# A change to a kernel

A Trainium2 kernel in raw Bass. Each change is traced through the code before it is run; then its result is given, and at the end why.

## The inputs

From the reference program:

~~~python
kernel_name = 'mk_cond_seq_d2_seqx_r2_79ede9'
~~~

The reference program's inputs, by name, type and shape:

~~~text
x: float32 [64, 128, 512]
cond_2048: float32 [64, 1024]
mask_BxSx1_fk1: float32 [64, 128, 1]
mask_BxS_ff1: float32 [64, 128]
L0_cond_ln_w: float32 [512]
L0_cond_ln_b: float32 [512]
L0_cond_Wq: float32 [512, 512]
L0_cond_bq: float32 [512]
L0_cond_Wk: float32 [512, 512]
L0_cond_bk: float32 [512]
L0_cond_Wv: float32 [512, 512]
L0_cond_bv: float32 [512]
L0_cond_W_emb: float32 [1024, 1024]
L0_cond_b_emb: float32 [1024]
L0_cond_ln2_w: float32 [512]
L0_cond_ln2_b: float32 [512]
L0_cond_W_out: float32 [512, 512]
L0_cond_b_out: float32 [512]
L1_cond_norm_w: float32 [512]
L1_cond_norm_b: float32 [512]
L1_cond_q_w: float32 [512, 512]
L1_cond_q_b: float32 [512]
L1_cond_k_w: float32 [512, 512]
L1_cond_k_b: float32 [512]
L1_cond_v_w: float32 [512, 512]
L1_cond_v_b: float32 [512]
L1_cond_emb_w: float32 [1024, 1024]
L1_cond_emb_b: float32 [1024]
L1_cond_sb_norm_w: float32 [512]
L1_cond_sb_norm_b: float32 [512]
L1_cond_out_w: float32 [512, 512]
L1_cond_out_b: float32 [512]
~~~

## The kernel

This version passes the check below. Parts that the changes do not touch are left out, as marked.

~~~python
# ... lines 1 to 4 stand in the diff
F32R = mybir.dt.float32r
ALU = mybir.AluOpType
ACT = mybir.ActivationFunctionType
AX_X = mybir.AxisListType.X
P = 128
PAIR = 2
RING = 3
RB = 64
BIG = -1000000.0
EPS = 1e-5
ROW_MASK = 96
ROW_SHIFT = 98
K_SCORE = 98
K_SHIFTED = 99
def seq(per, pair, k):
    return pair * per + k
def f32(ap):
    return ap.bitcast(F32)
def build(nc, T, out):
    x_d, cond_d = T["x"], T["cond_2048"]
    B, S, D = x_d.shape
    TE = cond_d.shape[1]
    NP = B // PAIR
    C = D // P
    H0, H1 = 8, 16
    HC = H1 // C
    D0, D1 = D // H0, D // H1
# ... lines 32 to 36 left out
    with root:
        def sem(name):
            return root.enter_context(nc.semaphore(name))
        def sb(ctx, name, shape, dt=F32):
            return ctx.enter_context(nc.sbuf_tensor(name, shape, dt))
        ps = [root.enter_context(nc.psum_tensor(f"bank{i}", [P, 512], F32)) for i in range(8)]
        w_hi = sb(root, "w_hi", [P, 4, C, D], F32R)
        w_lo = sb(root, "w_lo", [P, 4, C, D], F32R)
        ident = sb(root, "ident", [P, P])
        ones = sb(root, "ones", [RB, P], F32R)
        bias_rows = sb(root, "bias_rows", [RB, 3, D], F32R)
# ... lines 48 to 67 left out
        setup_common(nc, T, sem, sb, ps, ident, ones, half_gain, half_shift, vec, vec_rows, n_vec, vcol,
                     mask_col, mask_hi, mask_lo, mask_d, eps, neg_half, B, D, C, KE)
        with ExitStack() as ctx:
            key_bias = sb(ctx, "key_bias", [P, D], F32R)
            mask_rows = sb(ctx, "mask_rows", [P, B * P], F32R)
            setup_weights(nc, 0, [("L0_cond_Wq", "L0_cond_bq"), ("L0_cond_Wk", "L0_cond_bk"),
                                  ("L0_cond_Wv", "L0_cond_bv"), ("L0_cond_W_out", "L0_cond_b_out")],
                          "L0_cond_ln_w", "L0_cond_ln_b", T, sem, sb, ps, w_hi, w_lo, bias_rows, vec, vec_rows,
                          vcol, D, C, key_bias=key_bias)
            layer0(nc, ctx, sem, sb, ps, x_d, x1_d, w_hi, w_lo, ident, ones, bias_rows, key_bias, mask_rows,
                   half_gain, half_shift, mask_col, mask_hi, mask_lo, eps, neg_half, B, NP, D, C, H0, D0)
        with ExitStack() as ctx:
            qk_bias = sb(ctx, "qk_bias", [P, 2, C])
            setup_weights(nc, 1, [("L1_cond_q_w", "L1_cond_q_b"), ("L1_cond_k_w", "L1_cond_k_b"),
                                  ("L1_cond_v_w", "L1_cond_v_b"), ("L1_cond_out_w", "L1_cond_out_b")],
                          "L1_cond_norm_w", "L1_cond_norm_b", T, sem, sb, ps, w_hi, w_lo, bias_rows, vec, vec_rows,
                          vcol, D, C, qk_bias=qk_bias)
            layer1(nc, ctx, sem, sb, ps, x1_d, out, w_hi, w_lo, ident, ones, bias_rows, qk_bias,
                   half_gain, half_shift, mask_col, mask_d, eps, neg_half, B, NP, D, C, HC, H1, D1)
def setup_common(nc, T, sem, sb, ps, ident, ones, half_gain, half_shift, vec, vec_rows, n_vec, vcol,
                 mask_col, mask_hi, mask_lo, mask_d, eps, neg_half, B, D, C, KE):
    with ExitStack() as ctx:
# ... lines 90 to 118 left out
        def _(sp):
# ... lines 120 to 128 left out
        def _(pool):
# ... lines 130 to 135 left out
            nc.gpsimd.memset(f32(ones[:]), 1.0).then_inc(consts_ready, 1)
        @block.scalar
        def _(act):
            act.wait_ge(small_in, 16 * len(loads))
            nc.scalar.activation(cond_tanh[:], cond[:], ACT.Tanh, scale=0.5).then_inc(tanh_ready, 1)
# ... lines 141 to 148 left out
        def _(dve):
            dve.wait_ge(small_in, 16 * len(loads))
            nc.vector.tensor_scalar(cond_half[:], cond[:], 0.5, None, ALU.mult).then_inc(cond_step, 1)
            nc.vector.tensor_scalar(mask_term[:], mask_in[:], -1.0, 1.0, ALU.mult, ALU.add).then_inc(mask_step, 1)
            dve.wait_ge(mask_step, 1)
            nc.vector.tensor_scalar(mask_term[:], mask_term[:], BIG, None, ALU.mult).then_inc(mask_step, 1)
# ... lines 155 to 167 left out
            nc.vector.scalar_tensor_tensor(cond_silu[:], cond_tanh[:], 1.0, cond_half[:], ALU.add,
                                           ALU.mult).then_inc(cond_step, 1)
            dve.wait_ge(vec_ready, 1)
            for n, pre in enumerate((("L0_cond_b_emb", "L0_cond_ln2_w", "L0_cond_ln2_b"),
# ... lines 172 to 174 left out
                for c in range(C):
                    nc.vector.tensor_scalar(one_scale[:, n, c, :], ps[4 + n][:, c * B:(c + 1) * B], vcol(be, c),
                                            1.0, ALU.add, ALU.add)
                    last = nc.vector.tensor_scalar(shift[:, n, c, :], ps[4 + n][:, (C + c) * B:(C + c + 1) * B],
                                                   vcol(be, C + c), None, ALU.add)
                last.then_inc(emb_step, 1)
                dve.wait_ge(emb_step, 3 * n + 1)
                for c in range(C):
                    nc.vector.tensor_scalar(half_gain[:, n, c, :], one_scale[:, n, c, :], vcol(gw, c), 0.5,
                                            ALU.mult, ALU.mult)
                    last = nc.vector.scalar_tensor_tensor(shift[:, n, c, :], one_scale[:, n, c, :], vcol(gb, c),
                                                          shift[:, n, c, :], ALU.mult, ALU.add)
                last.then_inc(emb_step, 1)
                dve.wait_ge(emb_step, 3 * n + 2)
                nc.vector.tensor_scalar(half_shift[:, n], shift[:, n], 0.5, None, ALU.mult).then_inc(emb_step, 1)
        @block.tensor
        def _(pe):
# ... lines 192 to 210 left out
def setup_weights(nc, layer, mats, lnw, lnb, T, sem, sb, ps, w_hi, w_lo, bias_rows, vec, vec_rows, vcol, D, C,
                  key_bias=None, qk_bias=None):
    with ExitStack() as ctx:
        raw = [sb(ctx, f"raw{layer}_{n}", [P, C, D]) for n in range(4)]
        bias_in = sb(ctx, f"bias_in{layer}", [1, 4, D])
        bias_f = sb(ctx, f"bias_f{layer}", [1, 4, D])
        raw_in = [sem(f"raw_in{layer}_{n}") for n in range(4)]
# ... lines 218 to 226 left out
        def _(sp):
# ... lines 228 to 232 left out
        def _(pool):
            nc.gpsimd.memset(f32(bias_rows[:]), 0.0).then_inc(cleared, 1)
# ... lines 235 to 240 left out
        def _(pe):
# ... lines 242 to 254 left out
        def _(act):
            for n in range(4):
                act.wait_ge(folded, n + 1)
                nc.scalar.activation(w_hi[:, n], raw[n][:], ACT.Copy).then_inc(split, 1)
        @block.vector
        def _(dve):
            dve.wait_ge(bias_loaded, 64)
            dve.wait_ge(cleared, 3 if key_bias is not None else 1)
            done = 0
            for n in range(4):
                dve.wait_ge(raw_in[n], 16)
                if qk_bias is not None and n < 2:
                    dve.wait_ge(bias_ps, n + 1)
                    r = vec_rows[mats[n][1]][0]
                    nc.vector.tensor_tensor(qk_bias[:, n, :], ps[n][:, 0:C], vec[:, r:r + C], ALU.add)
                else:
                    if n < 3:
                        dve.wait_ge(bias_ps, n + 1)
                        nc.vector.tensor_tensor(bias_f[:, n, :], ps[n][0:1, :], bias_in[:, n, :],
                                                ALU.add).then_inc(bias_step, 1)
                    else:
                        nc.vector.tensor_copy(bias_f[:, n, :], bias_in[:, n, :]).then_inc(bias_step, 1)
                    hi, lo = ((key_bias[0:1, :], key_bias[32:33, :]) if n == 1 else
                              (bias_rows[0:1, rows_of[n], :], bias_rows[32:33, rows_of[n], :]))
                    done += 1
                    dve.wait_ge(bias_step, done)
                    nc.vector.tensor_copy(hi, bias_f[:, n, :]).then_inc(bias_step, 1)
                    done += 1
                    dve.wait_ge(bias_step, done)
                    nc.vector.tensor_tensor(lo, bias_f[:, n, :], f32(hi), ALU.subtract)
                for c in range(C):
                    if n < 3:
                        last = nc.vector.tensor_scalar(raw[n][:, c, :], raw[n][:, c, :], vcol(lnw, c), None, ALU.mult)
                if n < 3:
                    last.then_inc(folded, 1)
                else:
                    nc.vector.tensor_copy(raw[n][:], raw[n][:]).then_inc(folded, 1)
                dve.wait_ge(split, n + 1)
                nc.vector.tensor_tensor(w_lo[:, n], raw[n][:], f32(w_hi[:, n]), ALU.subtract)
def project_rows(nc, w_hi, w_lo, m, a_hi, a_lo, b, bank, C, ones, bias):
    yield nc.tensor.matmul(bank[:, :], ones[:], bias, start=True, stop=False)
    for c in range(C):
        yield nc.tensor.matmul(bank[:, :], a_hi[:, c, b, :], w_hi[:, m, c, :], start=False, stop=False)
        yield nc.tensor.matmul(bank[:, :], a_lo[:, c, b, :], w_hi[:, m, c, :], start=False, stop=False)
        yield nc.tensor.matmul(bank[:, :], a_hi[:, c, b, :], w_lo[:, m, c, :], start=False, stop=(c == C - 1))
def project_features(nc, w_hi, w_lo, m, f, a_hi, a_lo, dst, C, first):
    fs = slice(f * P, (f + 1) * P)
    for c in range(C):
        nc.tensor.matmul(dst, w_hi[:, m, c, fs], a_hi[:, c], start=(first and c == 0), stop=False)
        nc.tensor.matmul(dst, w_hi[:, m, c, fs], a_lo[:, c], start=False, stop=False)
        last = nc.tensor.matmul(dst, w_lo[:, m, c, fs], a_hi[:, c], start=False, stop=(c == C - 1))
    return last
def run(steps):
    last = None
# ... lines 309 to 314 stand in the diff
        body(i, False, True, False)
    body(NP - 2, False, False, False)
    body(NP - 1, False, False, True)
def layer0(nc, ctx, sem, sb, ps, x_d, x1_d, w_hi, w_lo, ident, ones, bias_rows, key_bias, mask_rows,
           half_gain, half_shift, mask_col, mask_hi, mask_lo, eps, neg_half, B, NP, D, C, H, DH):
    Q, K, V, O = range(4)
    BQ, BV, BO = range(3)
    HB = 2
    DV = P + 1
    DY = P + HB
    xr = sb(ctx, "xr", [P, RING, PAIR, D])
    xn = sb(ctx, "xn", [P, PAIR, D])
    xT_hi = sb(ctx, "xT_hi", [P, C, PAIR, P], F32R)
    xT_lo = sb(ctx, "xT_lo", [P, C, PAIR, P], F32R)
    k_neg = sb(ctx, "k_neg", [P, C, PAIR])
    k_exp = sb(ctx, "k_exp", [P, C, PAIR, P])
    q_max = sb(ctx, "q_max", [P, PAIR, H])
    q_exp = sb(ctx, "q_exp", [P, PAIR, D])
    qT = sb(ctx, "qT", [P, PAIR, C, P])
    k_rows = sb(ctx, "k_rows", [P, PAIR, C, P])
    v = sb(ctx, "v", [P, PAIR, C, DV])
    k_sum = sb(ctx, "k_sum", [P, PAIR, C])
    q_sum = sb(ctx, "q_sum", [P, PAIR, H])
    att = sb(ctx, "att", [P, PAIR, C, DY])
    z = sb(ctx, "z", [P, PAIR, D])
    g = sb(ctx, "g", [P, PAIR, C, P])
# ... lines 341 to 353 left out
    gains = sb(ctx, "gains", [P, 2, C, PAIR])
    mask_now = sb(ctx, "mask_now", [P, PAIR])
    seen = sb(ctx, "seen", [P, 1])
    s = {n: sem("l0_" + n) for n in (
        "preset", "rows_preset", "rows_in", "masks", "x_in", "stats", "var", "var_eps", "rstd", "xn", "xT_ps", "xT_hi", "xT_lo",
        "kT_ps", "k_neg", "k_exp", "q_ps", "q_max", "q_less", "q_exp", "v_ps", "v", "q_tr", "k_tr", "qT", "k_rows",
        "att_ps", "k_sum", "att", "y_ps", "q_sum", "y", "y_stats", "y_var", "y_var_eps", "y_rstd", "z", "z_ps", "gains",
        "g", "tanh", "silu", "h_hi", "h_lo", "o_ps", "x1", "stored")}
    block = ctx.enter_context(nc.Block())
    @block.sync
    def _(sp):
# ... lines 365 to 368 left out
        def load(pair, slot):
            sp.dma_start(xr[:, slot], x_d[bass.ds(pair * PAIR, PAIR)].rearrange("b t d -> t b d")).then_inc(s["x_in"], 16)
# ... lines 371 to 386 left out
    def _(pool):
        nc.gpsimd.memset(f32(mask_rows[:]), 1.0).then_inc(s["rows_preset"], 1)
        def inverse_root(n, var, e, to, var_eps_sem, rstd_sem, pair):
            nc.gpsimd.tensor_tensor(e[:], var[:, :, 1], eps[:], ALU.add).then_inc(var_eps_sem, 1)
            pool.wait_ge(var_eps_sem, seq(1, pair, 1))
            nc.gpsimd.tensor_tensor(to[:], e[:], neg_half[:], ALU.pow).then_inc(rstd_sem, 1)
        def end(prev):
            pool.wait_ge(s["y_var"], seq(1, prev, 1))
            inverse_root(0, mv_y, ve_y, rstd_y, s["y_var_eps"], s["y_rstd"], prev)
            nc.gpsimd.tensor_copy(gains[:, 0], half_gain[:, 0, :, bass.ds(prev * PAIR, PAIR)])
            nc.gpsimd.tensor_copy(gains[:, 1], half_shift[:, 0, :, bass.ds(prev * PAIR, PAIR)]).then_inc(s["gains"], 1)
        def norm(pair):
            pool.wait_ge(s["var"], seq(1, pair, 1))
            inverse_root(1, mv, ve, rstd, s["var_eps"], s["rstd"], pair)
# ... lines 401 to 417 left out
    def _(dve):
# ... lines 419 to 423 left out
        def row_stats(pair, slot):
            dve.wait_ge(s["x_in"], seq(16, pair, 16) if not isinstance(pair, int) or pair > 0 else 32)
            for b in range(PAIR):
                nc.vector.bn_stats(stats[:, b], xr[:, slot, b]).then_inc(s["stats"], 1)
            dve.wait_ge(s["stats"], seq(PAIR, pair, PAIR))
# ... lines 429 to 432 left out
        def norm(pair, slot):
            dve.wait_ge(s["rstd"], seq(1, pair, 1))
            for b in range(PAIR):
                nc.vector.tensor_scalar(xn[:, b], xr[:, slot, b], mv[:, b, 0:1], rstd[:, b:b + 1], ALU.subtract,
                                        ALU.mult).then_inc(s["xn"], 1)
        def x_low(pair, banks):
            for b in range(PAIR):
                dve.wait_ge(s["xT_hi"], seq(PAIR, pair, b + 1))
                nc.vector.tensor_tensor(xT_lo[:, :, b, :], banks[b][:, :].rearrange("p (c t) -> p c t", c=C),
                                        f32(xT_hi[:, :, b, :]), ALU.subtract).then_inc(s["xT_lo"], 1)
        def end_norm(prev):
            dve.wait_ge(s["y_rstd"], seq(1, prev, 1))
            for b in range(PAIR):
                nc.vector.tensor_scalar(z[:, b], z[:, b], mv_y[:, b, 0:1], rstd_y[:, b:b + 1], ALU.subtract,
                                        ALU.mult).then_inc(s["z"], 1)
        def end_gate(prev):
            dve.wait_ge(s["gains"], seq(1, prev, 1))
            for b in range(PAIR):
                dve.wait_ge(s["z_ps"], seq(PAIR, prev, b + 1))
                for c in range(C):
                    last = nc.vector.tensor_scalar(g[:, b, c, :], ps[6 + b][:, c * P:(c + 1) * P],
                                                   gains[:, 0, c, b:b + 1], gains[:, 1, c, b:b + 1], ALU.mult, ALU.add)
                last.then_inc(s["g"], 1)
            for b in range(PAIR):
                dve.wait_ge(s["tanh"], seq(PAIR, prev, b + 1))
                nc.vector.scalar_tensor_tensor(hs[:, b], th[:, b], 1.0, g[:, b], ALU.add,
                                               ALU.mult).then_inc(s["silu"], 1)
        def end_add(prev, slot):
            if isinstance(prev, int) and prev > 0:
                dve.wait_ge(s["stored"], seq(16 * PAIR, prev - 1, 16 * PAIR))
            for b in range(PAIR):
                dve.wait_ge(s["o_ps"], seq(PAIR, prev, b + 1))
                nc.vector.tensor_tensor(x1[:, b], ps[b][:, :], xr[:, slot, b], ALU.add).then_inc(s["x1"], 1)
# ... lines 466 to 471 left out
        def query_shift(i, b):
            q3 = ps[2 + b][:, :].rearrange("p (h d) -> p h d", h=H)
# ... lines 474 to 476 left out
            nc.vector.tensor_tensor(q_exp[:, b].rearrange("p (h d) -> p h d", h=H), q3,
                                    q_max[:, b].unsqueeze(2).broadcast_to([P, H, DH]),
# ... lines 479 to 484 left out
        def weights_of(i):
            for b in range(PAIR):
                banks = ((0, 1), (6, 7))[b]
                dve.wait_ge(s["att_ps"], seq(PAIR, i, b + 1))
                for j in range(2):
                    a = ps[banks[j]][:, 0:2 * DV].rearrange("p (c d) -> p c d", c=2)
# ... lines 491 to 493 left out
                for j in range(2):
                    a = ps[banks[j]][:, 0:2 * DV].rearrange("p (c d) -> p c d", c=2)
                    for r in range(2):
                        rows, cols = slice(64 * r, 64 * r + 64), slice(64 * r, 64 * r + 64)
                        last = nc.vector.tensor_tensor(
                            att[rows, b, 2 * j:2 * j + 2, cols], a[rows, :, cols],
                            k_sum[rows, b, 2 * j:2 * j + 2].unsqueeze(2).broadcast_to([64, 2, 64]), ALU.mult)
                last.then_inc(s["att"], 1)
        def outputs(i):
            for b in range(PAIR):
                banks = ((4, 5), (2, 3))[b]
                dve.wait_ge(s["y_ps"], seq(PAIR, i, b + 1))
                for j in range(2):
                    a = ps[banks[j]][:, 0:2 * DY].rearrange("p (c d) -> p c d", c=2)
# ... lines 508 to 511 left out
                for j in range(2):
                    a = ps[banks[j]][:, 0:2 * DY].rearrange("p (c d) -> p c d", c=2)
                    for c in range(2):
                        last = nc.vector.tensor_tensor(
# ... lines 516 to 518 left out
                            ALU.mult)
# ... lines 520 to 530 left out
        def body(i, first, more, last):
# ... lines 532 to 538 left out
            if not first:
                end_gate(i - 1)
# ... lines 541 to 548 left out
            outputs(i)
        bodies(dve, NP, body)
        end_norm(NP - 1)
        end_gate(NP - 1)
        end_add(NP - 1, (NP - 1) % RING)
    @block.scalar
    def _(act):
        def x_high(pair, banks):
            for b in range(PAIR):
                act.wait_ge(s["xT_ps"], seq(PAIR, pair, b + 1))
                nc.scalar.activation(xT_hi[:, :, b, :], banks[b][:, :].rearrange("p (c t) -> p c t", c=C),
                                     ACT.Copy).then_inc(s["xT_hi"], 1)
        def key_exps(i):
            for j in range(2):
                act.wait_ge(s["k_neg"], seq(2, i, j + 1))
                for c in (2 * j, 2 * j + 1):
                    for b in range(PAIR):
                        at = (c - 2 * j) * PAIR * P + b * P
                        last = nc.scalar.activation(k_exp[:, c, b, :], ps[j][:, at:at + P], ACT.Exp,
                                                    bias=k_neg[:, c, b:b + 1])
# ... lines 569 to 573 left out
        def tanhs(prev):
            for b in range(PAIR):
                act.wait_ge(s["g"], seq(PAIR, prev, b + 1))
                nc.scalar.activation(th[:, b], g[:, b], ACT.Tanh).then_inc(s["tanh"], 1)
        def h_high(prev):
            for b in range(PAIR):
                act.wait_ge(s["silu"], seq(PAIR, prev, b + 1))
                nc.scalar.activation(h_hi[:, :, b, :], hs[:, b], ACT.Copy).then_inc(s["h_hi"], 1)
        def values(i, b):
            act.wait_ge(s["v_ps"], seq(PAIR, i, b + 1))
            nc.scalar.activation(v[:, b, :, 0:P], ps[4 + b][:, :].rearrange("p (c d) -> p c d", c=C), ACT.Copy,
                                 scale=mask_now[:, b:b + 1]).then_inc(s["v"], 1)
# ... lines 586 to 592 left out
        def body(i, first, more, last):
# ... lines 594 to 600 left out
            values(i, 0)
            if not first:
                h_high(i - 1)
            values(i, 1)
# ... lines 605 to 609 left out
        h_high(NP - 1)
    @block.tensor
    def _(pe):
        pe.wait_ge(s["preset"], 2)
        pe.wait_ge(s["rows_in"], 32)
        def x_transposed(pair):
            for b in range(PAIR):
                pe.wait_ge(s["xn"], seq(PAIR, pair, b + 1))
                for c in range(C):
                    last = nc.tensor.transpose(ps[2 + b][:, c * P:(c + 1) * P], xn[:, b, c * P:(c + 1) * P], ident[:])
                last.then_inc(s["xT_ps"], 1)
        def z_transposed(prev):
            for b in range(PAIR):
# ... lines 623 to 625 left out
                last.then_inc(s["z_ps"], 1)
        def out_rows(prev):
            for b in range(PAIR):
                pe.wait_ge(s["h_lo"], seq(PAIR, prev, b + 1))
                run(project_rows(nc, w_hi, w_lo, O, h_hi, h_lo, b, ps[b], C, ones,
                                 bias_rows[:, BO, :])).then_inc(s["o_ps"], 1)
        x_transposed(0)
        def body(i, first, more, last):
            pe.wait_ge(s["xT_lo"], seq(PAIR, i, PAIR))
            for f in range(C):
# ... lines 636 to 638 left out
                done = project_features(nc, w_hi, w_lo, K, f, xT_hi, xT_lo, dst, C, False)
                if f % 2:
                    done.then_inc(s["kT_ps"], 1)
            if not first:
                pe.wait_ge(s["y"], seq(PAIR, i - 1, PAIR))
            for b in range(PAIR):
                run(project_rows(nc, w_hi, w_lo, Q, xT_hi, xT_lo, b, ps[2 + b], C, ones,
                                 bias_rows[:, BQ, :])).then_inc(s["q_ps"], 1)
            if not first:
                z_transposed(i - 1)
            for b in range(PAIR):
                run(project_rows(nc, w_hi, w_lo, V, xT_hi, xT_lo, b, ps[4 + b], C, ones,
                                 bias_rows[:, BV, :])).then_inc(s["v_ps"], 1)
            pe.wait_ge(s["k_exp"], seq(2, i, 2))
            if not first:
                out_rows(i - 1)
            for b in range(PAIR):
                pe.wait_ge(s["q_exp"], seq(PAIR, i, b + 1))
                pe.wait_ge(s["v"], seq(PAIR, i, b + 1 if b == 0 else PAIR))
                for c in range(C):
                    done = nc.tensor.transpose(ps[(6, 4)[b]][:, c * P:(c + 1) * P], q_exp[:, b, c * P:(c + 1) * P],
                                               ident[:])
                done.then_inc(s["q_tr"], 1)
                for c in range(C):
                    done = nc.tensor.transpose(ps[(7, 5)[b]][:, c * P:(c + 1) * P], k_exp[:, c, b, :], ident[:])
                done.then_inc(s["k_tr"], 1)
            if not last:
                x_transposed(i + 1)
            for b in range(PAIR):
                banks = ((0, 1), (6, 7))[b]
# ... lines 669 to 672 left out
                for c in range(C):
                    done = nc.tensor.matmul(ps[banks[c // 2]][:, (c % 2) * DV:(c % 2 + 1) * DV], k_rows[:, b, c, :],
                                            v[:, b, c, :], start=True, stop=True)
                done.then_inc(s["att_ps"], 1)
            if not last:
                pe.wait_ge(s["xT_lo"], seq(PAIR, i + 1, PAIR))
            for b in range(PAIR):
                banks = ((4, 5), (2, 3))[b]
                pe.wait_ge(s["att"], seq(PAIR, i, b + 1))
                for c in range(C):
                    done = nc.tensor.matmul(ps[banks[c // 2]][:, (c % 2) * DY:(c % 2 + 1) * DY], qT[:, b, c, :],
                                            att[:, b, c, :], start=True, stop=True)
                done.then_inc(s["y_ps"], 1)
        bodies(pe, NP, body)
        z_transposed(NP - 1)
        out_rows(NP - 1)
def layer1(nc, ctx, sem, sb, ps, x1_d, out, w_hi, w_lo, ident, ones, bias_rows, qk_bias,
           half_gain, half_shift, mask_col, mask_d, eps, neg_half, B, NP, D, C, HC, H, DH):
    Q, K, V, O = range(4)
    BV, BO = 1, 2
    DV = DH + 1
    HB = 512 // P
    HY = H // 2
    xr = sb(ctx, "xr1", [P, RING, PAIR, D])
    xn = sb(ctx, "xn1", [P, PAIR, D])
    xT_hi = sb(ctx, "xT_hi1", [P, C, PAIR, P], F32R)
    xT_lo = sb(ctx, "xT_lo1", [P, C, PAIR, P], F32R)
# ... lines 700 to 703 left out
    v = sb(ctx, "v1", [P, PAIR, H, DV])
    top = sb(ctx, "top", [P, PAIR, H])
    top_T = sb(ctx, "top_T", [H, PAIR, P], F32R)
    prob = sb(ctx, "prob", [P, PAIR, H, P])
    p_sum = sb(ctx, "p_sum", [P, PAIR, H])
    z = sb(ctx, "z1", [P, PAIR, D])
    g = sb(ctx, "g1", [P, PAIR, C, P])
    th = sb(ctx, "th1", [P, PAIR, C, P])
    hs = sb(ctx, "hs1", [P, PAIR, C, P])
    h_hi = sb(ctx, "h_hi1", [P, C, PAIR, P], F32R)
    h_lo = sb(ctx, "h_lo1", [P, C, PAIR, P], F32R)
    y_out = sb(ctx, "y_out", [P, PAIR, D])
    stats = sb(ctx, "stats1", [P, PAIR, 6])
    stats_y = sb(ctx, "stats_y1", [P, PAIR, 6])
    mv = sb(ctx, "mv1", [P, PAIR, 2])
    mv_y = sb(ctx, "mv_y1", [P, PAIR, 2])
    ve = sb(ctx, "ve1", [P, PAIR])
    ve_y = sb(ctx, "ve_y1", [P, PAIR])
    rstd = sb(ctx, "rstd1", [P, PAIR])
    rstd_y = sb(ctx, "rstd_y1", [P, PAIR])
    gains = sb(ctx, "gains1", [P, 2, C, PAIR])
    mask_now = sb(ctx, "mask_now1", [P, PAIR])
    seen = sb(ctx, "seen1", [P, 1])
    s = {n: sem("l1_" + n) for n in (
        "preset", "x_in", "stats", "var", "var_eps", "rstd", "xn", "xT_ps", "xT_hi", "xT_lo", "masks",
        "qk_ps", "qk_hi", "qk_lo", "stack", "v_ps", "v", "s_ps", "top", "top_ps", "top_T",
        "shift0", "shift1", "w_ps", "prob", "y_ps", "p_sum", "y", "y_stats", "y_var", "y_var_eps", "y_rstd", "z",
        "z_ps", "gains", "g", "tanh", "silu", "h_hi", "h_lo", "o_ps", "out", "stored")}
    STACK_DMAS = HC * 3 + 1
# ... lines 733 to 739 stand in the diff
    X_BANKS = (7, 6)
    T_BANKS = (7, 6)
    block = ctx.enter_context(nc.Block())
    @block.sync
    def _(sp):
        sp.wait_ge(s["preset"], 2)
        def load(pair, slot):
            sp.dma_start(xr[:, slot], x1_d[bass.ds(pair * PAIR, PAIR)].rearrange("b t d -> t b d")).then_inc(s["x_in"], 16)
        load(0, 0)
        load(1, 1)
        def restack(i, first):
            if not first:
                sp.wait_ge(s["w_ps"], seq(PAIR * C, i - 1, PAIR * C))
            sp.dma_start(f32(stack[ROW_MASK:ROW_MASK + 2, 1]).rearrange("r a c b t -> r (a c) (b t)"),
                         mask_d[:, bass.ds(i * PAIR, PAIR)].rearrange("r b t -> r (b t)").unsqueeze(1)
                         .broadcast_to([2, H, PAIR * P])).then_inc(s["stack"], 16)
            sp.wait_ge(s["qk_lo"], seq(2 * C, i, 2 * C))
            for a in range(HC):
                rows = slice(DH * a, DH * a + DH)
                for r, (q, k) in enumerate(((Q_HI, K_HI), (Q_LO, K_HI), (Q_HI, K_LO))):
                    sp.dma_start(f32(stack[DH * r:DH * r + DH, :, a]),
                                 f32(parts[rows, q:k + 1:k - q])).then_inc(s["stack"], 16)
        def shift(i, b):
            sp.wait_ge(s["top_T"], seq(PAIR, i, b + 1))
            sp.dma_start(f32(stack[ROW_SHIFT:ROW_SHIFT + 1, 0, :, :, b, :]).rearrange("o a c t -> o (a c) t"),
                         f32(top_T[:, b, :])).then_inc(s[f"shift{b}"], 16)
        def store(prev, b):
# ... lines 767 to 785 left out
    def _(pool):
        nc.gpsimd.memset(f32(stack[ROW_MASK:ROW_MASK + 3]), 1.0).then_inc(s["preset"], 1)
        def end_rstd(prev, b):
            pool.wait_ge(s["y_var"], seq(PAIR, prev, b + 1))
            nc.gpsimd.tensor_tensor(ve_y[:, b:b + 1], mv_y[:, b, 1:2], eps[:, 0:1], ALU.add).then_inc(s["y_var_eps"], 1)
# ... lines 791 to 793 left out
        def end_gains(prev):
            nc.gpsimd.tensor_copy(gains[:, 0], half_gain[:, 1, :, bass.ds(prev * PAIR, PAIR)])
            nc.gpsimd.tensor_copy(gains[:, 1], half_shift[:, 1, :, bass.ds(prev * PAIR, PAIR)]).then_inc(s["gains"], 1)
        def norm(pair):
            pool.wait_ge(s["var"], seq(1, pair, 1))
            nc.gpsimd.tensor_tensor(ve[:], mv[:, :, 1], eps[:], ALU.add).then_inc(s["var_eps"], 1)
            pool.wait_ge(s["var_eps"], seq(1, pair, 1))
# ... lines 801 to 821 left out
    def _(dve):
        nc.vector.memset(v[:], 1.0).then_inc(s["preset"], 1)
        nc.vector.memset(seen[:], 0.0).then_inc(s["out"], PAIR)
        def row_stats(pair, slot):
            dve.wait_ge(s["x_in"], seq(16, pair, 16) if not isinstance(pair, int) or pair > 0 else 32)
            for b in range(PAIR):
                nc.vector.bn_stats(stats[:, b], xr[:, slot, b]).then_inc(s["stats"], 1)
            dve.wait_ge(s["stats"], seq(PAIR, pair, PAIR))
            nc.vector.tensor_copy(seen[:], eps[:, 0:1])
            for b in range(PAIR):
                last = nc.vector.bn_aggr(mv[:, b], stats[:, b])
            last.then_inc(s["var"], 1)
        def norm(pair, slot):
            dve.wait_ge(s["rstd"], seq(1, pair, 1))
            for b in range(PAIR):
                nc.vector.tensor_scalar(xn[:, b], xr[:, slot, b], mv[:, b, 0:1], rstd[:, b:b + 1], ALU.subtract,
                                        ALU.mult).then_inc(s["xn"], 1)
        def x_low(pair, b):
            dve.wait_ge(s["xT_hi"], seq(PAIR, pair, b + 1))
            nc.vector.tensor_tensor(xT_lo[:, :, b, :], ps[X_BANKS[b]][:, :].rearrange("p (c t) -> p c t", c=C),
                                    f32(xT_hi[:, :, b, :]), ALU.subtract).then_inc(s["xT_lo"], 1)
        def qk_low(i, n):
            for c in range(C):
                if c % 2 == 0:
                    dve.wait_ge(s["qk_hi"], seq(2 * C, i, (1 - n) * C + c + 2))
                at = (c % 2) * PAIR * P
                nc.vector.scalar_tensor_tensor(
# ... lines 849 to 856 stand in the diff
                                        negate=True).then_inc(s["top"], 1)
        def end_outputs(prev, b):
            banks = Y_BANKS[b]
            dve.wait_ge(s["y_ps"], seq(PAIR, prev, b + 1))
            for j in range(2):
                a = ps[banks[j]][:, 0:HY * DV].rearrange("p (h d) -> p h d", h=HY)
                last = nc.vector.reciprocal(p_sum[:, b, HY * j:HY * j + HY], a[:, :, DH])
            last.then_inc(s["p_sum"], 1)
            dve.wait_ge(s["p_sum"], seq(PAIR, prev, b + 1))
            for j in range(2):
                a = ps[banks[j]][:, 0:HY * DV].rearrange("p (h d) -> p h d", h=HY)
                last = nc.vector.tensor_tensor(
                    z[:, b, HY * DH * j:HY * DH * (j + 1)].rearrange("p (h d) -> p h d", h=HY), a[:, :, 0:DH],
                    p_sum[:, b, HY * j:HY * j + HY].unsqueeze(2).broadcast_to([P, HY, DH]), ALU.mult)
            last.then_inc(s["y"], 1)
            dve.wait_ge(s["y"], seq(PAIR, prev, b + 1))
            nc.vector.bn_stats(stats_y[:, b], z[:, b]).then_inc(s["y_stats"], 1)
            dve.wait_ge(s["y_stats"], seq(PAIR, prev, b + 1))
            nc.vector.tensor_copy(seen[:], eps[:, 0:1])
            nc.vector.bn_aggr(mv_y[:, b], stats_y[:, b]).then_inc(s["y_var"], 1)
        def end_norm(prev, b):
# ... lines 878 to 891 stand in the diff
        def end_add(prev, slot, b):
            if isinstance(prev, int) and prev > 0:
                dve.wait_ge(s["stored"], seq(16 * PAIR, prev - 1, 16 * PAIR))
            dve.wait_ge(s["o_ps"], seq(PAIR, prev, b + 1))
            nc.vector.tensor_tensor(y_out[:, b], ps[O_BANKS[b]][:, :], xr[:, slot, b], ALU.add).then_inc(s["out"], 1)
        row_stats(0, 0)
        norm(0, 0)
        x_low(0, 0)
        x_low(0, 1)
        def body(i, first, more, last):
            qk_low(i, 1)
            if not last:
                row_stats(i + 1, (i + 1) % RING)
            qk_low(i, 0)
            if not last:
                norm(i + 1, (i + 1) % RING)
            if not first:
# ... lines 909 to 933 stand in the diff
            end_add(NP - 1, (NP - 1) % RING, b)
    @block.scalar
    def _(act):
        def x_high(pair, b):
            act.wait_ge(s["xT_ps"], seq(PAIR, pair, b + 1))
            nc.scalar.activation(xT_hi[:, :, b, :], ps[X_BANKS[b]][:, :].rearrange("p (c t) -> p c t", c=C),
                                 ACT.Copy).then_inc(s["xT_hi"], 1)
        def qk_high(i, n, chunks):
            for c in chunks:
                if c % 2 == 0:
                    act.wait_ge(s["qk_ps"], seq(C, i, (1 - n) * 2 + c // 2 + 1))
                at = (c % 2) * PAIR * P
                nc.scalar.activation(parts[:, HI[n], c].rearrange("p b t -> p (b t)"),
                                     ps[QK_BANKS[n][c // 2]][:, at:at + PAIR * P], ACT.Identity,
                                     bias=qk_bias[:, n, c:c + 1]).then_inc(s["qk_hi"], 1)
        def exps(prev, b):
            for j in range(C):
                act.wait_ge(s["w_ps"], seq(PAIR * C, prev, b * C + j + 1))
                nc.scalar.activation(prob[:, b, HB * j:HB * j + HB, :],
                                     ps[W_BANKS[j]][:, :].rearrange("p (h t) -> p h t", h=HB),
                                     ACT.Exp).then_inc(s["prob"], 1)
        def values(i, b):
# ... lines 956 to 961 stand in the diff
        def h_high(prev, b):
            act.wait_ge(s["silu"], seq(PAIR, prev, b + 1))
            nc.scalar.activation(h_hi[:, :, b, :], hs[:, b], ACT.Copy).then_inc(s["h_hi"], 1)
        def shift_out(i, b):
            act.wait_ge(s["top_ps"], seq(PAIR, i, b + 1))
            nc.scalar.activation(top_T[:, b, :], ps[T_BANKS[b]][0:H, 0:P], ACT.Copy).then_inc(s["top_T"], 1)
        act.wait_ge(s["preset"], 2)
        x_high(0, 0)
        x_high(0, 1)
        def body(i, first, more, last):
            nc.scalar.activation(mask_now[:], mask_col[:, 1, bass.ds(i * PAIR, PAIR)], ACT.Copy).then_inc(s["masks"], 1)
            qk_high(i, 1, (0, 1))
            if not first:
                exps(i - 1, 0)
            qk_high(i, 1, (2, 3))
            if not first:
                exps(i - 1, 1)
            qk_high(i, 0, range(C))
# ... lines 980 to 1007 stand in the diff
        def z_transposed(prev, b):
            pe.wait_ge(s["z"], seq(PAIR, prev, b + 1))
            for c in range(C):
                last = nc.tensor.transpose(ps[Z_BANKS[b]][:, c * P:(c + 1) * P], z[:, b, c * P:(c + 1) * P], ident[:])
            last.then_inc(s["z_ps"], 1)
        def out_rows(prev, b):
            pe.wait_ge(s["h_lo"], seq(PAIR, prev, b + 1))
            run(project_rows(nc, w_hi, w_lo, O, h_hi, h_lo, b, ps[O_BANKS[b]], C, ones,
                             bias_rows[:, BO, :])).then_inc(s["o_ps"], 1)
        def projected(i, n, chunks):
            for f in chunks:
                dst = ps[QK_BANKS[n][f // 2]][:, (f % 2) * PAIR * P:(f % 2 + 1) * PAIR * P]
                done = project_features(nc, w_hi, w_lo, n, f, xT_hi, xT_lo, dst, C, True)
# ... lines 1021 to 1028 stand in the diff
                if b == 0 and j < 2:
                    pe.wait_ge(s["out"], seq(PAIR, prev, j + 1))
                if b == 0 and j == 2:
                    pe.wait_ge(s["top_T"], seq(PAIR, prev, PAIR))
                if b == 1:
                    pe.wait_ge(s["prob"], seq(PAIR * C, prev, j + 1))
                for a in range(HC):
                    last = nc.tensor.matmul(ps[W_BANKS[j]][:, a * P:(a + 1) * P], stack[0:K_SHIFTED, 1, a, j, b, :],
                                            stack[0:K_SHIFTED, 0, a, j, b, :], start=True, stop=True)
                last.then_inc(s["w_ps"], 1)
        def mixed(prev, b):
            pe.wait_ge(s["prob"], seq(PAIR * C, prev, C + 2 * (b + 1)))
            for h in range(H):
# ... lines 1042 to 1054 stand in the diff
                    last = nc.tensor.matmul(ps[S_BANKS[j]][:, a * P:(a + 1) * P], stack[0:K_SCORE, 0, a, j, b, :],
                                            stack[0:K_SCORE, 1, a, j, b, :], start=True, stop=True)
                last.then_inc(s["s_ps"], 1)
        def shift_row(i, b, last):
            pe.wait_ge(s["top"], seq(PAIR * C, i, C * (b + 1)))
# ... lines 1060 to 1067 stand in the diff
            if not first:
                weight_scores(i - 1, 0)
            projected(i, 1, (2, 3))
# ... lines 1071 to 1105 stand in the diff
            out_rows(NP - 1, b)
_INS = ["x", "cond_2048", "mask_BxSx1_fk1", "mask_BxS_ff1", "L0_cond_ln_w", "L0_cond_ln_b", "L0_cond_Wq",
        "L0_cond_bq", "L0_cond_Wk", "L0_cond_bk", "L0_cond_Wv", "L0_cond_bv", "L0_cond_W_emb", "L0_cond_b_emb",
        "L0_cond_ln2_w", "L0_cond_ln2_b", "L0_cond_W_out", "L0_cond_b_out", "L1_cond_norm_w", "L1_cond_norm_b",
        "L1_cond_q_w", "L1_cond_q_b", "L1_cond_k_w", "L1_cond_k_b", "L1_cond_v_w", "L1_cond_v_b",
        "L1_cond_emb_w", "L1_cond_emb_b", "L1_cond_sb_norm_w", "L1_cond_sb_norm_b", "L1_cond_out_w",
        "L1_cond_out_b"]
def kernel(**inputs):
    import numpy as _np
    import concourse.bacc as _bacc
    from concourse import mybir as _mybir
    from concourse.bass_utils import run_bass_kernel_spmd as _run
    nc = _bacc.Bacc("TRN2", target_bir_lowering=False, num_devices=1)
    arrays, tensors = {}, {}
    for name in _INS:
        a = _np.ascontiguousarray(inputs[name])
        arrays[f"in_{name}"] = a
        tensors[name] = nc.dram_tensor(f"in_{name}", a.shape, _mybir.dt.from_np(a.dtype), kind="ExternalInput").ap()
    out = nc.dram_tensor("out", inputs["x"].shape, _mybir.dt.float32, kind="ExternalOutput").ap()
    build(nc, tensors, out)
    r = _run(nc, [arrays], core_ids=[0])
    return r.results[0]["out"]
~~~

## The check

Each version is built for the chip and then run in the instruction-level simulator with its race detector on. The run must end, and the outputs must be finite and agree with the reference within bounds. A version can fail by a data race, a semaphore race, a deadlock, NaN or inf, wrong values, a read of memory that it has not written, or a refusal by the build. The simulator fills memory that was never written with NaN and refuses most reads of bytes that still belong to an earlier tile.

## Change 1, to the kernel above

~~~diff
--- before.py
+++ after.py
@@ -1,4 +1,5 @@
 from contextlib import ExitStack
+from itertools import islice, zip_longest
 import concourse.bass as bass
 from concourse import mybir
 F32 = mybir.dt.float32
@@ -309,6 +310,9 @@
     for last in steps:
         pass
     return last
+def woven(one, other, n=None):
+    for _ in islice(zip_longest(one, other), n):
+        pass
 def bodies(eng, NP, body):
     body(0, True, True, False)
     with eng.Fori(1, NP - 2) as i:
@@ -733,7 +737,7 @@
     QK_BANKS = ((2, 3), (0, 1))
     W_BANKS = (4, 5, 6, 7)
     Y_BANKS = ((4, 5), (6, 7))
-    V_BANKS = (0, 6)
+    V_BANKS = (0, 1)
     S_BANKS = (2, 3, 0, 1)
     Z_BANKS = (4, 5)
     O_BANKS = (4, 5)
@@ -849,8 +853,8 @@
                     parts[:, LO[n], c].rearrange("p b t -> p (b t)"), ps[QK_BANKS[n][c // 2]][:, at:at + PAIR * P],
                     qk_bias[:, n, c:c + 1], f32(parts[:, HI[n], c]).rearrange("p b t -> p (b t)"), ALU.add,
                     ALU.subtract).then_inc(s["qk_lo"], 1)
-        def maxima(i, b):
-            for j in range(C):
+        def maxima(i, b, banks):
+            for j in banks:
                 dve.wait_ge(s["s_ps"], seq(PAIR * C, i, b * C + j + 1))
                 nc.vector.tensor_reduce(top[:, b, :].rearrange("p (a c) -> p a c", c=C)[:, :, j],
                                         ps[S_BANKS[j]][:, :].rearrange("p (h t) -> p h t", h=HB), AX_X, ALU.max,
@@ -878,14 +882,6 @@
             dve.wait_ge(s["y_rstd"], seq(PAIR, prev, b + 1))
             nc.vector.tensor_scalar(z[:, b], z[:, b], mv_y[:, b, 0:1], rstd_y[:, b:b + 1], ALU.subtract,
                                     ALU.mult).then_inc(s["z"], 1)
-        def end_gate(prev, b):
-            if b == 0:
-                dve.wait_ge(s["gains"], seq(1, prev, 1))
-            dve.wait_ge(s["z_ps"], seq(PAIR, prev, b + 1))
-            for c in range(C):
-                last = nc.vector.tensor_scalar(g[:, b, c, :], ps[Z_BANKS[b]][:, c * P:(c + 1) * P],
-                                               gains[:, 0, c, b:b + 1], gains[:, 1, c, b:b + 1], ALU.mult, ALU.add)
-            last.then_inc(s["g"], 1)
         def end_silu(prev, b):
             dve.wait_ge(s["tanh"], seq(PAIR, prev, b + 1))
             nc.vector.scalar_tensor_tensor(hs[:, b], th[:, b], 1.0, g[:, b], ALU.add, ALU.mult).then_inc(s["silu"], 1)
@@ -909,25 +905,23 @@
                 for b in range(PAIR):
                     end_outputs(i - 1, b)
                     end_norm(i - 1, b)
-                end_gate(i - 1, 0)
-                end_gate(i - 1, 1)
                 end_silu(i - 1, 0)
-            maxima(i, 0)
-            if not first:
-                end_silu(i - 1, 1)
-            maxima(i, 1)
+            maxima(i, 0, (0, 1))
             if not last:
                 x_low(i + 1, 0)
                 x_low(i + 1, 1)
             if not first:
+                end_silu(i - 1, 1)
+            maxima(i, 0, (2, 3))
+            if not first:
                 end_add(i - 1, (i - 1) % RING, 0)
+            maxima(i, 1, range(C))
+            if not first:
                 end_add(i - 1, (i - 1) % RING, 1)
         bodies(dve, NP, body)
         for b in range(PAIR):
             end_outputs(NP - 1, b)
             end_norm(NP - 1, b)
-        for b in range(PAIR):
-            end_gate(NP - 1, b)
         for b in range(PAIR):
             end_silu(NP - 1, b)
         for b in range(PAIR):
@@ -956,6 +950,14 @@
             act.wait_ge(s["v_ps"], seq(PAIR, i, b + 1))
             nc.scalar.activation(v[:, b, :, 0:DH], ps[V_BANKS[b]][:, :].rearrange("p (h d) -> p h d", h=H), ACT.Copy,
                                  scale=mask_now[:, b:b + 1]).then_inc(s["v"], 1)
+        def gate(prev, b):
+            if b == 0:
+                act.wait_ge(s["gains"], seq(1, prev, 1))
+            act.wait_ge(s["z_ps"], seq(PAIR, prev, b + 1))
+            for c in range(C):
+                last = nc.scalar.activation(g[:, b, c, :], ps[Z_BANKS[b]][:, c * P:(c + 1) * P], ACT.Identity,
+                                            scale=gains[:, 0, c, b:b + 1], bias=gains[:, 1, c, b:b + 1])
+            last.then_inc(s["g"], 1)
         def tanh(prev, b):
             act.wait_ge(s["g"], seq(PAIR, prev, b + 1))
             nc.scalar.activation(th[:, b], g[:, b], ACT.Tanh).then_inc(s["tanh"], 1)
@@ -980,28 +982,35 @@
             act.wait_ge(s["masks"], seq(1, i, 1))
             values(i, 0)
             if not first:
+                gate(i - 1, 0)
                 tanh(i - 1, 0)
-                tanh(i - 1, 1)
+            values(i, 1)
+            if not first:
                 h_high(i - 1, 0)
-                h_high(i - 1, 1)
-            values(i, 1)
             if not last:
                 x_high(i + 1, 0)
                 x_high(i + 1, 1)
+            if not first:
+                gate(i - 1, 1)
+                tanh(i - 1, 1)
+                h_high(i - 1, 1)
             shift_out(i, 0)
             shift_out(i, 1)
         bodies(act, NP, body)
         exps(NP - 1, 0)
         exps(NP - 1, 1)
         for b in range(PAIR):
+            gate(NP - 1, b)
             tanh(NP - 1, b)
         for b in range(PAIR):
             h_high(NP - 1, b)
     @block.tensor
     def _(pe):
         pe.wait_ge(s["preset"], 2)
-        def x_transposed(pair, b):
+        def x_transposed(pair, b, first):
             pe.wait_ge(s["xn"], seq(PAIR, pair, b + 1))
+            if not first:
+                pe.wait_ge(s["y"], seq(PAIR, pair - 2, PAIR))
             for c in range(C):
                 last = nc.tensor.transpose(ps[X_BANKS[b]][:, c * P:(c + 1) * P], xn[:, b, c * P:(c + 1) * P], ident[:])
             last.then_inc(s["xT_ps"], 1)
@@ -1021,8 +1030,12 @@
                 if f % 2:
                     done.then_inc(s["qk_ps"], 1)
         def value_rows(i, b):
-            run(project_rows(nc, w_hi, w_lo, V, xT_hi, xT_lo, b, ps[V_BANKS[b]], C, ones,
-                             bias_rows[:, BV, :])).then_inc(s["v_ps"], 1)
+            pe.wait_ge(s["qk_lo"], seq(2 * C, i, 2 * (b + 1)))
+            done = None
+            for done in project_rows(nc, w_hi, w_lo, V, xT_hi, xT_lo, b, ps[V_BANKS[b]], C, ones,
+                                     bias_rows[:, BV, :]):
+                yield
+            done.then_inc(s["v_ps"], 1)
         def weight_scores(prev, b):
             pe.wait_ge(s[f"shift{b}"], seq(16, prev, 16))
             for j in range(C):
@@ -1042,13 +1055,14 @@
                 j, a = h // HY, h % HY
                 last = nc.tensor.matmul(ps[Y_BANKS[b][j]][:, a * DV:(a + 1) * DV], prob[:, b, h, :], v[:, b, h, :],
                                         start=True, stop=True)
+                yield
             last.then_inc(s["y_ps"], 1)
         def scores(i, b):
             if b == 0:
                 pe.wait_ge(s["stack"], seq(16 * STACK_DMAS, i, 16 * STACK_DMAS))
             for j in range(C):
-                if b == 0 and j == 2:
-                    pe.wait_ge(s["v"], seq(PAIR, i, 1))
+                if b == 0 and j >= 2:
+                    pe.wait_ge(s["v"], seq(PAIR, i, j - 1))
                 if b == 1:
                     pe.wait_ge(s["top"], seq(PAIR * C, i, j + 1))
                 for a in range(HC):
@@ -1060,8 +1074,8 @@
             if not last:
                 pe.wait_ge(s["xT_lo"], seq(PAIR, i + 1, b + 1))
             nc.tensor.transpose(ps[T_BANKS[b]][0:H, 0:P], top[:, b, :], ident[:]).then_inc(s["top_ps"], 1)
-        x_transposed(0, 0)
-        x_transposed(0, 1)
+        x_transposed(0, 0, True)
+        x_transposed(0, 1, True)
         def body(i, first, more, last):
             pe.wait_ge(s["xT_lo"], seq(PAIR, i, PAIR))
             projected(i, 1, (0, 1))
@@ -1071,35 +1085,30 @@
             if not first:
                 weight_scores(i - 1, 1)
             projected(i, 0, range(C))
-            if not first:
-                mixed(i - 1, 0)
-            pe.wait_ge(s["qk_lo"], seq(2 * C, i, 2))
-            value_rows(i, 0)
-            if not first:
-                mixed(i - 1, 1)
+            outputs = [() if first else mixed(i - 1, b) for b in range(PAIR)]
+            woven(outputs[0], value_rows(i, 0))
+            values1 = value_rows(i, 1)
+            woven(outputs[1], values1, H // 2)
+            if not first:
                 z_transposed(i - 1, 0)
+            woven(outputs[1], values1)
+            scores(i, 0)
+            if not last:
+                x_transposed(i + 1, 0, first)
+                x_transposed(i + 1, 1, first)
+            if not first:
                 z_transposed(i - 1, 1)
-            scores(i, 0)
-            value_rows(i, 1)
-            if not last:
-                x_transposed(i + 1, 0)
+                out_rows(i - 1, 0)
             scores(i, 1)
-            if not last:
-                pe.wait_ge(s["v"], seq(PAIR, i, PAIR))
-                x_transposed(i + 1, 1)
-            if not first:
-                out_rows(i - 1, 0)
             shift_row(i, 0, last)
             if not first:
                 out_rows(i - 1, 1)
-            if last:
-                pe.wait_ge(s["v"], seq(PAIR, i, PAIR))
             shift_row(i, 1, last)
         bodies(pe, NP, body)
         for b in range(PAIR):
             weight_scores(NP - 1, b)
         for b in range(PAIR):
-            mixed(NP - 1, b)
+            run(mixed(NP - 1, b))
         for b in range(PAIR):
             z_transposed(NP - 1, b)
         for b in range(PAIR):
~~~

### Trace

1. The hunks, in order.
- Imports gain `islice, zip_longest`; `woven` alternates two generators.
- `V_BANKS` goes from `(0, 6)` to `(0, 1)`.
- `maxima` takes a bank list and is split; it touches `top` and `S_BANKS`.
- `end_gate` leaves VectorE, and `gate` on ScalarE writes `g` from `Z_BANKS`, with waits on `gains` and `z_ps`.
- The VectorE body is reordered around `x_low`, `end_silu` and `end_add`.
- The ScalarE body is reordered around `values`, `gate`, `tanh`, `h_high` and `x_high`.
- `x_transposed` gains a wait on `y`.
- `value_rows` and `mixed` become generators; `value_rows` waits on `qk_lo`.
- `scores` waits on `v` for `j >= 2`.
- The TensorE body weaves `mixed(i-1, b)` with `value_rows(i, b)`.

2. Sizes. `ps` banks have 512 columns and `project_rows` fills one with D columns. Layer 0 has H0 = 8 and slices of 64, so D = 512, C = 4, H = H1 = 16, HC = 4, DH = 32, DV = 33. `S_BANKS` and `W_BANKS` have four entries for `range(C)`, which agrees.

3. `woven` mechanics. At trip 0 `outputs` holds two `()`, so `zip_longest` simply drains the value generators. `woven(outputs[1], values1, H // 2)` takes exactly 8 rounds, leaving both generators resumable; `islice` with a count stops without pulling a ninth. The later `woven(outputs[1], values1)` continues from there. For the tail, `run(mixed(...))` drains the generator, so its final `last.then_inc(s["y_ps"], 1)` is emitted. No issue in the control flow itself.

4. Bank 1 for `value_rows(i, 1)`. `QK_BANKS[1]` is (0, 1), used by `projected(i, 1)`. The wait is `seq(8, i, 2 * (b + 1))`: 8i+2 for b = 0 and 8i+4 for b = 1. VectorE runs `qk_low(i, 1)` first, c = 0, 1 from bank 0 and c = 2, 3 from bank 1, and c = 0 and c = 2 wait for the `qk_hi` of both chunks of their bank, so ScalarE's reads are done too. Both banks are free when written. `scores` j = 2 writes bank 0 after `v` 2i+1 and j = 3 writes bank 1 after 2i+2, so `values` has read each first.

5. Banks 6 and 7. `x_transposed(i+1)` writes them after `scores(i, 0)`. They last held y of pair i-1, b = 1. For a middle trip i = 3, the pair argument is 4, and the wait is `seq(2, 2, 2)` = all `y` of pair 2, after `end_outputs(2, 1)`. At trip 0 `first` skips this wait and no y exists. `shift_row` reuses them behind `xT_lo`, which closes that.

6. `gate`. `ACT.Identity` with [P, 1] `scale` and `bias` from SBUF and a PSUM input is a form ScalarE takes: the Trainium skill's ScalarE page gives `func(scale * in + bias)` with immediates or per-partition pointers. Gains come behind `s["gains"]`. `tanh` waits on `g`. Does `g` get overwritten before `end_silu` of the earlier pair reads it? ScalarE's `h_high(prev, b)` waited for that `silu` one trip earlier, so it does not.

7. Deadlock question, trip i = 1. TensorE reaches `z_transposed(0, 0)` after 8 woven rounds; VectorE's `end_norm(0, 0)` needs `y_ps` 1, emitted in the first weave. ScalarE `gate(0, 0)` follows `values(1, 0)`, whose `v_ps` is in that weave as well. `end_silu(0, 0)` then precedes `maxima(1, 0, (0, 1))`. `x_low(2, b)` needs `x_high`, which needs `h_high(0, 0)` and the transposes issued before `scores(1, 1)`. `end_silu(0, 1)` needs `gate(0, 1)`, fed by `z_transposed(0, 1)`, also before `scores(1, 1)`. `end_add(0, 0)` needs `out_rows(0, 0)`, again before it. No cycle in the printed lines.

8. Buffer `v`. `mixed(i-1, b)` reads `v[:, b, h, :]` of pair i-1 for h = 0..15. ScalarE overwrites all heads: `nc.scalar.activation(v[:, b, :, 0:DH], ...)`, behind `act.wait_ge(s["v_ps"], seq(PAIR, i, b + 1))`. Previously `mixed(i - 1, 0)` preceded `value_rows(i, 0)` entirely, so `v_ps` also covered the reads. Does it still?

9. Count for i = 1, b = 0. `project_rows` yields 1 + 3*4 = 13 matmuls; `mixed` yields 16. Each round emits one head, then one value matmul. Round 1: head 0 and the bias matmul. Round 13: head 12 and the last value matmul, `stop=True`. In round 14 head 13 is emitted, then `value_rows` runs `done.then_inc(s["v_ps"], 1)`, which attaches to the value matmul emitted in round 13. Rounds 15 and 16 emit heads 14 and 15.

10. Therefore `v_ps` reaches 2*1+1 = 3 when the thirteenth value matmul completes, with heads 13, 14 and 15 still behind it in the TensorE queue. The Trainium skill's TensorE page says matmuls start and end in program order, which orders heads 0..12 only. ScalarE may then write `v[:, 0, 13:16, 0:32]` while or before heads 13..15 read pair 0's values there.

11. Another wait that would close it? Ahead of `values(i, 0)` in ScalarE's queue are `exps(i - 1, ...)` (`w_ps`), `qk_high` (`qk_ps`) and `masks`; each counts work earlier than the weave. `y_ps`, which the last head raises, is waited on only by VectorE, and ScalarE meets its consequences first in `gate(i - 1, 0)`, after `values(i, 0)`. Nothing orders the two.

12. The b = 1 half. 8 rounds, then `z_transposed(i - 1, 0)`, then rounds 9 to 16: the same 13 against 16, so heads 13..15 of `v[:, 1]` are exposed too. `gate(i - 1, 0)` ahead of `values(i, 1)` shows at most that `z_ps` for b = 0 fired, which sits before round 9. It repeats on every trip with i ≥ 1, and trip 0 is clear because `outputs` is empty.

13. Weighing. The bank moves, the gate's new engine and the waits on `y` hold. The unordered write of `v` against the last three heads of `mixed` is certain in the order of semaphores from trip 1 on; whether bytes actually get damaged depends on timing, but the race detector looks at the ordering. The forecast is a data race on `v` in SBUF, ahead of any wrong value.

Verdict before the run: it fails with a data race (chance of passing: 6 in 100).

### Result

The version failed with a data race.

~~~text
RaceCondition: Single-core race (core 0)
WRITE(v1) without proper synchronization with prior op READ(v1) which is PE instruction #6210, but this WRITE is only synchronized with PE instructions through #6209.
Prior Instruction I-3547 :  PE Matmult out=[dt.float32@bank5_set+165:[[512, 128], [1, 33]]] in=[dt.float32@v1_set+429:[[1056, 128], [1, 33]], dt.float32@prob_set+1664:[[4096, 128], [1, 128]]] start_tensor_calc=True stop_tensor_calc=True tile_size=(128, 128) tile_position=(0, 0) 
Current Instruction I-2952 : ACT Activation wait:S[l1_v_ps]>=R[Activation_tmp_2949] out=[dt.float32@v1_set:[[1056, 128], [33, 16], [1, 32]]] in=[dt.float32@bank0_set:[[512, 128], [1, 512]], 0, dt.float32@mask_now1_set:[[2, 128], [1, 1]], 0] func=ActivationFunctionType.Copy  update:S[l1_v]++1
~~~

## Trying a fix

Steps 9, 10 and 12 found this: `v1_set+429` is 13 * 33 and `prob_set+1664` is 13 * 128, head 13 at PE #6210, while ACT's `l1_v_ps` wait covers PE only through #6209. Both weaves need a three-head lead for `mixed`.

~~~diff
--- before.py
+++ after.py
@@ -1087,6 +1087,8 @@
             projected(i, 0, range(C))
             outputs = [() if first else mixed(i - 1, b) for b in range(PAIR)]
+            woven(outputs[0], (), H - 3 * C - 1)
             woven(outputs[0], value_rows(i, 0))
             values1 = value_rows(i, 1)
+            woven(outputs[1], (), H - 3 * C - 1)
             woven(outputs[1], values1, H // 2)
             if not first:
~~~

The lead is 16 - 13 = 3 heads, so head 15 is issued just before the thirteenth value matmul in each weave (8 + 5 rounds for b = 1). The increment of `v_ps` then covers every read of `v`. `mixed` already waited on `prob` first, so no wait changes order, and trip 0 draws nothing from `()`. The remaining risk is a second fault, likely around `gains` or left-out Pool lines, hidden behind this one. Chance of passing: 87 in 100.

The patched version passed the check.

With both three-head leads in place the check found no missing order; the patched version was not run on a chip. The b = 1 hunk was not tested alone. The patch cures the fault and keeps the weave of thirteen rounds: the three heads without a value matmul beside them are now heads 0 to 2 instead of 13 to 15. A wait on `y_ps` of the earlier pair in `values`, left out on trip 0, was another place. The forecast's doubt about `gains` was a guess about left-out Pool lines, and the check found no fault there.

## Why change 1 failed

The deciding rule, from code and message, is that a semaphore covers only matmuls up to its increment. The Trainium skill's architecture page calls unsynchronised access a real hazard. Before the change, `mixed(i - 1, 0)` stood wholly ahead of `value_rows(i, 0)`.

On a chip. Actual damage is not run and depends on whether three short matmuls finish before ScalarE reaches head 13.

The trace in hindsight. The forecast was right, and by the real cause.

Step 5 is false in "`shift_row` reuses them behind `xT_lo`, which closes that": that wait stands under `if not last:`. On the last trip the banks are protected by `top`, raised by `maxima`, which VectorE runs after `end_outputs(i - 1, 1)`.

The result settles step 11's doubt for b = 0: no other wait orders the write. Step 12's b = 1 half is not named by the message; it follows from the same count, and the patched version gives that weave the same lead. Step 7 rests partly on left-out lines, such as the producer of `h_lo`; the patched version keeps the TensorE order that the step follows, except for the three leading heads, and it ran to the end.

To carry over. When two matmul streams are interleaved, count both lengths and see which reads now follow the increment that used to cover them; a buffer's overwrite has to be ordered after its last reader, for instance by a wait or by the issue order ahead of the increment it waits on.
